# Graph attention layer with residual, ELU and layer normalisation

A Trainium2 kernel in raw Bass, and a series of changes to it. Each change is traced through the code, then its result is given.

Rows are handled in 16 superblocks of 512, and each superblock walks 4 groups of 2048 entity columns; a group is 10 items, "A" items of two 128-column tiles whose scores ACT starts in `z_a`, and "D" items of one tile that DVE starts in `z_d`. PE's `add_mask` adds the masked row shift onto those scores, ACT's `exponential` turns them into `probs_a` or `probs_d`, and PE's `weigh` accumulates them against `ent_aug` in one of two `acc` banks chosen by superblock parity. Ahead of time, DVE builds the masks, the row guard and `s_row` for the next superblock; `s_row` is spread by PE through the next `acc` bank, copied out by `keep_s`, and the bank is then zeroed by `clear_acc`. DVE also normalises the previous superblock, with a starting guess from GpSimd, which stores the result. Counting semaphores such as `z_masked`, `probs_made`, `probs_used` and `s_kept` order the engines.

## The reference

~~~python
import numpy as np
import jax
import jax.numpy as jnp
def _softmax(x, axis=-1):
    return jax.nn.softmax(x, axis=axis)
def _gelu(x):
    return jax.nn.gelu(x, approximate=True)
def _silu(x):
    return jax.nn.silu(x)
def _sigmoid(x):
    return jax.nn.sigmoid(x)
def _layernorm(x, axis=-1, eps=1e-5):
    m = jnp.mean(x, axis=axis, keepdims=True)
    v = jnp.var(x, axis=axis, keepdims=True)
    return (x - m) / jnp.sqrt(v + eps)
def _scatter_add(tgt, idx, src, axis=0):
    return tgt.at[idx].add(src)
def _segment_sum(src, seg, n):
    return jax.ops.segment_sum(src, seg, n)
kernel_name = 'mk_adj_resnorm_d1_adj_64_b69400'
def setup_inputs(seed: int = 0):
    np.random.seed(seed)
    _w = jnp.asarray
    def _rec_inputs():
        import jax
        import jax.numpy as jnp
        _gk = jax.random.key(seed)
        x = -9.806e-05 + 1 * jax.random.normal(jax.random.fold_in(_gk, 1), (8192, 64), jnp.float32)
        _a = jax.random.bernoulli(jax.random.fold_in(_gk, 2), 0.000488281, (8192, 8192))
        _a = jnp.logical_or(_a, jnp.swapaxes(_a, -1, -2))
        _a = jnp.logical_or(_a, jnp.eye(8192, dtype=bool))
        adj = _a.astype(jnp.int32)
        return x, adj
    x, adj = _rec_inputs()
    def _L0_gnn_setup():
        import jax, jax.numpy as jnp
        import numpy as np
        ALPHA = 0.2
        NEG_BIG = -9000000000000000.0
        key = jax.random.key(seed)
        k1, k2, k3, k4, k5 = jax.random.split(key, 5)
        N, M, F_in, F_out = (8192, 8192, 64, 64)
        item_embs = jax.random.normal(k1, (N, F_in), dtype=jnp.float32)
        entity_embs = jax.random.normal(k2, (M, F_in), dtype=jnp.float32)
        adj = jax.random.randint(k3, (N, M), 0, 2, dtype=jnp.int32)
        W = jax.random.normal(k4, (F_in, F_out), dtype=jnp.float32)
        a = jax.random.normal(k5, (2 * F_out, 1), dtype=jnp.float32)
        return {'item_embs': item_embs, 'entity_embs': entity_embs, 'adj': adj, 'W': W, 'a': a}
    _L0_gnn_all = _L0_gnn_setup()
    _L0_gnn_in = {k: v for k, v in _L0_gnn_all.items() if k in ('entity_embs', 'W', 'a', )}
    del _L0_gnn_all
    return {
        "x": x,
        "adj": adj,
        "L0_gnn_entity_embs": _L0_gnn_in["entity_embs"],
        "L0_gnn_W": _L0_gnn_in["W"],
        "L0_gnn_a": _L0_gnn_in["a"],
    }
def reference(x, adj, L0_gnn_entity_embs, L0_gnn_W, L0_gnn_a):
    import jax
    import jax.numpy as jnp
    def _L0_gnn_ref(item_embs, entity_embs, adj, W, a):
        import jax, jax.numpy as jnp
        import numpy as np
        ALPHA = 0.2
        NEG_BIG = -9000000000000000.0
        F_out = W.shape[1]
        Wh = item_embs @ W
        We = entity_embs @ W
        a1 = a[:F_out, 0]
        a2 = a[F_out:, 0]
        scores = (Wh @ a1)[:, None] + (We @ a2)[None, :]
        e = jnp.where(scores > 0, scores, ALPHA * scores)
        e = jnp.where(adj > 0, e, NEG_BIG)
        attention = jax.nn.softmax(e, axis=1)
        entity_emb_weighted = attention @ entity_embs
        h_prime = entity_emb_weighted + item_embs
        return jax.nn.elu(h_prime)
    x = _layernorm(x + _L0_gnn_ref(x, L0_gnn_entity_embs, adj, L0_gnn_W, L0_gnn_a), axis=-1)
    return x
_drawn_inputs = setup_inputs
def setup_inputs(seed=0):
    import zlib
    import numpy as np
    out = dict(_drawn_inputs(seed))
    spreads = {}
    factors = {}
    for name, (base, spread) in spreads.items():
        noise = np.random.default_rng([zlib.crc32(name.encode()), seed]).standard_normal(out[name].shape)
        drawn = base * np.exp(spread * noise) if base else spread * noise
        out[name] = jnp.asarray(drawn.astype(out[name].dtype))
    for name, factor in factors.items():
        out[name] = (out[name] * factor).astype(out[name].dtype)
    return out
~~~

## The kernel

This version passes the check below.

~~~python
from contextlib import ExitStack
import concourse.bass as bass
from concourse import mybir
ALU = mybir.AluOpType
ACT = mybir.ActivationFunctionType
AX_X = mybir.AxisListType.X
F32 = mybir.dt.float32
BF16 = mybir.dt.bfloat16
I32 = mybir.dt.int32
P = 128
ROWS_PER_SB = 512
RB = ROWS_PER_SB // P
GROUP_COLS = 2048
GT = GROUP_COLS // P
SLOTS = 6
EDGE = 2.0 ** -64
FROM_EDGE = 2.0 ** 64
NO_MAX = -3.0e38
ALPHA = 0.2
EPS = 1e-5
LEAD = 5
X_BUFS = 3
CYCLE = 3
ORDER = "ADADAADADA"
ITEMS = []
for _kind in ORDER:
    _first = sum(2 if k == "A" else 1 for k, _, _ in ITEMS)
    ITEMS.append((_kind, _first, sum(1 for k, _, _ in ITEMS if k == _kind)))
NI = len(ITEMS)
NA = ORDER.count("A")
ND = ORDER.count("D")
assert 2 * NA + ND == GT and NA % 2 == 0 and ND == RB
D_AT = [i for i, (k, _, _) in enumerate(ITEMS) if k == "D"]
SPREAD_S_AT, CLEAR_AT = 1, 8
def item_before(kind, nth, back):
    count = NA if kind == "A" else ND
    wrapped = (nth - back) % count
    where = [i for i, (k, _, q) in enumerate(ITEMS) if k == kind and q == wrapped][0]
    return where + NI * ((nth - back) // count)
def build_gat_layer(nc, x, adj, ent, W, a, out):
    N, M = adj.shape
    F = W.shape[0]
    FA = F + 1
    JT = M // P
    G = M // GROUP_COLS
    SB = N // ROWS_PER_SB
    assert W.shape[1] == F and N == SB * ROWS_PER_SB and M == G * GROUP_COLS
    with ExitStack() as ctx:
        def sb_t(name, shape, dt=F32):
            return ctx.enter_context(nc.sbuf_tensor(name, shape, dt))
        def sem(name):
            return ctx.enter_context(nc.semaphore(name))
        adj_in = sb_t("adj_in", [P, RB, GROUP_COLS], I32)
        mask = sb_t("mask", [P, SLOTS, RB, GROUP_COLS], BF16)
        t_row = sb_t("t_row", [P, M], BF16)
        ent_aug = sb_t("ent_aug", [P, JT, FA])
        probs_a = sb_t("probs_a", [P, 2, 2 * ROWS_PER_SB])
        probs_d = sb_t("probs_d", [P, 2, ROWS_PER_SB])
        s_row = sb_t("s_row", [P, 2, ROWS_PER_SB])
        x_sb = sb_t("x_sb", [P, X_BUFS, RB, F])
        t_col = sb_t("t_col", [P, JT])
        t_hi = sb_t("t_hi", [P, JT])
        t_lo = sb_t("t_lo", [P, JT])
        t_below = sb_t("t_below", [P, JT])
        t_ends_part = sb_t("t_ends_part", [P, 2])
        t_ends_col = sb_t("t_ends_col", [2, 1])
        t_ends_diag = sb_t("t_ends_diag", [2, 2])
        t_ends = sb_t("t_ends", [P, 2])
        t_ref = sb_t("t_ref", [P, 1])
        t_least = sb_t("t_least", [P, 1])
        t_shift = sb_t("t_shift", [P, 1])
        ident = sb_t("ident", [P, P])
        ident_bf = sb_t("ident_bf", [P, P], BF16)
        ones = sb_t("ones", [P, P])
        zeros_bf = sb_t("zeros_bf", [P, ROWS_PER_SB], BF16)
        w_in = sb_t("w_in", [F, F])
        w_t = sb_t("w_t", [F, F])
        a_in = sb_t("a_in", [F, 2])
        a_rep = sb_t("a_rep", [F, 2, P])
        wa = sb_t("wa", [P, 2, F])
        ent_sum = sb_t("ent_sum", [P, FA])
        diag = sb_t("diag", [P, 2, ROWS_PER_SB])
        v_diag = sb_t("v_diag", [P, 2, ROWS_PER_SB], BF16)
        s_col = sb_t("s_col", [P, RB])
        t_max_part = sb_t("t_max_part", [P, RB, G])
        t_max = sb_t("t_max", [P, RB])
        top = sb_t("top", [P, RB])
        guard = sb_t("guard", [P, RB])
        v_col = sb_t("v_col", [P, RB])
        no_edge = sb_t("no_edge", [P, 3, RB])
        dot_junk = sb_t("dot_junk", [P, RB, F])
        sums = sb_t("sums", [P, RB, FA])
        inv_den = sb_t("inv_den", [P, RB])
        h = sb_t("h", [P, RB, F])
        h_neg = sb_t("h_neg", [P, RB, F])
        y = sb_t("y", [P, RB, F])
        stat = sb_t("stat", [P, 6, RB])
        rstd_guess = sb_t("rstd_guess", [P, RB])
        minus_half = sb_t("minus_half", [P, RB])
        res = sb_t("res", [P, 2, RB, F])
        z_a = ctx.enter_context(nc.psum_tensor("z_a", [P, 2, 2 * ROWS_PER_SB], F32))
        z_d = ctx.enter_context(nc.psum_tensor("z_d", [P, 2, ROWS_PER_SB], F32))
        acc = ctx.enter_context(nc.psum_tensor("acc", [P, 2, 512], F32))
        small_in = sem("small_in")
        ent_in = sem("ent_in")
        x_in = sem("x_in")
        adj_arrived = [sem(f"adj_arrived{r}") for r in range(RB)]
        pool_done = sem("pool_done")
        consts_made = sem("consts_made")
        setup_pe = sem("setup_pe")
        setup_dve = sem("setup_dve")
        setup_self = sem("setup_self")
        t_diag_made = sem("t_diag_made")
        t_spread = sem("t_spread")
        t_row_made = sem("t_row_made")
        ent_summed = sem("ent_summed")
        banks_marked = sem("banks_marked")
        mask_made = sem("mask_made")
        max_made = sem("max_made")
        guard_made = sem("guard_made")
        s_spread = sem("s_spread")
        s_kept = sem("s_kept")
        s_made = sem("s_made")
        s_diag_made = sem("s_diag_made")
        guard_step = sem("guard_step")
        sums_step = sem("sums_step")
        center_step = sem("center_step")
        normalize_step = sem("normalize_step")
        var_made = sem("var_made")
        rstd_guessed = sem("rstd_guessed")
        z_a_written = sem("z_a_written")
        z_d_written = sem("z_d_written")
        z_masked = sem("z_masked")
        probs_made = sem("probs_made")
        probs_used = sem("probs_used")
        acc_done = sem("acc_done")
        acc_taken = sem("acc_taken")
        h_made = sem("h_made")
        elu_made = sem("elu_made")
        res_made = sem("res_made")
        out_done = sem("out_done")
        res_stored = sem("res_stored")
        x_tiles = x.rearrange("(s r p) f -> s p r f", r=RB, p=P)
        out_tiles = out.rearrange("(s r p) f -> s p r f", r=RB, p=P)
        scratch = mask[:, SLOTS - 1].bitcast(F32)
        scratch = scratch.rearrange("p r c -> p (r c)")[:, 0:JT * F].rearrange("p (t f) -> p t f", f=F)
        T_SPREADS = JT // RB
        assert (CYCLE * G) % SLOTS == 0 and CYCLE % X_BUFS == 0 and (SB - 4) % CYCLE == 0
        block = ctx.enter_context(nc.Block())
        def pick(tensor, index):
            names = " ".join("abc"[:len(tensor.shape) - 2])
            return tensor[:, bass.ds(index, 1)].rearrange(f"p o {names} -> p (o {names[0]}) {names[1:]}"
                                                          if names else "p o -> p o")
        def wait_apart(engine, *waits):
            values = [(signal, engine.to_reg(value)) for signal, value in waits]
            engine.wait_ge(pool_done, 3)
            for signal, value in values:
                engine.wait_ge(signal, value)
        @block.sync
        def _(sp):
            sp.dma_start(w_in[:], W).then_inc(small_in, 16)
            for c in range(2):
                sp.dma_start(a_in[:, c:c + 1], a[c * F:(c + 1) * F, :]).then_inc(small_in, 16)
            sp.dma_start(ent_aug[:, :, 0:F], ent.rearrange("(t p) f -> p t f", p=P)).then_inc(ent_in, 16)
            def load_group(s, g, fresh=False):
                n = s * G + g
                for r in range(RB):
                    if not fresh:
                        sp.wait_ge(max_made, n * RB + (r + 1 - RB))
                    sp.dma_start(adj_in[:, r, :],
                                 adj[bass.ds((s * RB + r) * P, P), bass.ds(g * GROUP_COLS, GROUP_COLS)]
                                 ).then_inc(adj_arrived[r], 16)
            def load_x(s):
                sp.dma_start(pick(x_sb, s % X_BUFS), x_tiles[bass.ds(s, 1)].rearrange("o p r f -> p (o r) f")
                             ).then_inc(x_in, 16)
            load_group(0, 0, fresh=True)
            sp.dma_start(x_sb[:, 0], x_tiles[0]).then_inc(x_in, 16)
            with sp.Fori(1, G) as g:
                load_group(0, g)
            with sp.Fori(1, X_BUFS) as s:
                with sp.Fori(0, G) as g:
                    load_group(s, g)
                wait_apart(sp, (x_in, s * 16))
                load_x(s)
            with sp.Fori(X_BUFS, SB) as s:
                with sp.Fori(0, G) as g:
                    load_group(s, g)
                wait_apart(sp, (x_in, s * 16), (res_made, s - (X_BUFS - 1)))
                load_x(s)
        @block.gpsimd
        def _(pool):
            nc.gpsimd.memset(ident[:], 0.0).then_inc(pool_done, 1)
            nc.gpsimd.memset(minus_half[:], -0.5).then_inc(pool_done, 1)
            pool.wait_ge(pool_done, 2)
            nc.gpsimd.affine_select(out=ident[:], in_=ident[:], compare_op=ALU.not_equal, fill=1.0, base=0,
                                    pattern=[[-1, P]], channel_multiplier=1).then_inc(pool_done, 1)
            pool.sem_inc(res_stored, 1)
            with pool.Fori(0, SB) as s:
                pool.wait_ge(var_made, s + 1)
                nc.gpsimd.tensor_tensor(rstd_guess[:], stat[:, 2, :], minus_half[:], ALU.pow
                                        ).then_inc(rstd_guessed, 1)
                pool.wait_ge(res_made, s + 1)
                pool.dma_start(out_tiles[bass.ds(s, 1)].rearrange("o p r f -> p (o r) f"),
                               pick(res, s % 2)).then_inc(out_done, 16)
                pool.wait_ge(out_done, s * 16 + 16)
                pool.sem_inc(res_stored, 1)
        @block.scalar
        def _(act):
            for q in range(T_SPREADS):
                act.wait_ge(t_spread, q + 1)
                nc.scalar.activation(t_row[:, q * ROWS_PER_SB:(q + 1) * ROWS_PER_SB], z_a[:, q % 2, 0:ROWS_PER_SB],
                                     ACT.Copy).then_inc(t_row_made, 1)
            def leaky(s, g, k):
                _, first, nth = ITEMS[k]
                n = s * G + g
                wait_apart(act, (probs_made, n * NI + (NI + item_before("A", nth, 2) + 1)))
                for u in range(2):
                    ins = nc.scalar.activation(z_a[:, nth % 2, u * ROWS_PER_SB:(u + 1) * ROWS_PER_SB],
                                               pick(s_row, s % 2), ACT.Relu,
                                               bias=t_hi[:, bass.ds(g * GT + (first + u), 1)])
                ins.then_inc(z_a_written, 1)
            def exponential(s, g, k):
                kind, first, nth = ITEMS[k]
                n = s * G + g
                wait_apart(act, (z_masked, n * NI + (SLOTS * NI + k + 1)),
                           (probs_used, n * NI + (NI + item_before(kind, nth, 2) + 1)))
                z, probs = (z_a, probs_a) if kind == "A" else (z_d, probs_d)
                for u in range(2 if kind == "A" else 1):
                    cols = slice(u * ROWS_PER_SB, (u + 1) * ROWS_PER_SB)
                    ins = nc.scalar.activation(probs[:, nth % 2, cols], z[:, nth % 2, cols], ACT.Exp,
                                               bias=t_lo[:, bass.ds(g * GT + (first + u), 1)])
                ins.then_inc(probs_made, 1)
            def group(s, g, following=None):
                for k in range(1, NI):
                    if ITEMS[k][0] == "A":
                        leaky(s, g, k)
                    exponential(s, g, k - 1)
                if following is not None:
                    leaky(*following, 0)
                exponential(s, g, NI - 1)
            def elu(s):
                act.wait_ge(h_made, s + 1)
                nc.scalar.activation(h_neg[:], h_neg[:], ACT.Exp).then_inc(elu_made, 1)
            def superblock(s, first=False, last=False):
                group(s, 0, (s, 1))
                if not first:
                    elu(s - 1)
                with act.Fori(1, G - 1) as g:
                    group(s, g, (s, g + 1))
                if last:
                    group(s, G - 1)
                else:
                    for k in range(1, NI):
                        if ITEMS[k][0] == "A":
                            leaky(s, G - 1, k)
                        exponential(s, G - 1, k - 1)
                    act.wait_ge(s_kept, s + 2)
                    leaky(s + 1, 0, 0)
                    exponential(s, G - 1, NI - 1)
            act.sem_inc(probs_made, NI)
            act.wait_ge(banks_marked, 1)
            act.wait_ge(s_kept, 1)
            leaky(0, 0, 0)
            superblock(0, first=True)
            with act.Fori(1, SB - 1) as s:
                superblock(s)
            superblock(SB - 1, last=True)
            elu(SB - 1)
        @block.tensor
        def _(pe):
            pe.wait_ge(small_in, 48)
            pe.wait_ge(consts_made, 1)
            pe.transpose(acc[0:F, 0, 0:F], w_in[:], ident[0:F, 0:F]).then_inc(setup_pe, 1)
            pe.wait_ge(setup_dve, 1)
            for c in range(2):
                mm = pe.matmul(acc[:, 0, c * F:(c + 1) * F], a_rep[:, c, :], w_t[:], start=True, stop=True)
            mm.then_inc(setup_pe, 1)
            pe.wait_ge(setup_dve, 4)
            pe.transpose(acc[0:2, 1, 0:P], t_ends_part[:], ident[:]).then_inc(setup_pe, 1)
            pe.wait_ge(setup_dve, 6)
            pe.matmul(acc[:, 1, 0:2], ones[0:2, :], t_ends_diag[:], start=True, stop=True).then_inc(setup_pe, 1)
            for q in range(T_SPREADS):
                pe.wait_ge(t_diag_made, q + 1)
                if q >= 2:
                    pe.wait_ge(t_row_made, q - 1)
                pe.matmul(z_a[:, q % 2, 0:ROWS_PER_SB], ones[:], diag[:, q % 2, :], start=True, stop=True
                          ).then_inc(t_spread, 1)
            for t in range(JT):
                mm = pe.matmul(acc[:, 0, 0:FA], ones[:], ent_aug[:, t, :], start=(t == 0), stop=(t == JT - 1))
            mm.then_inc(ent_summed, 1)
            pe.wait_ge(t_row_made, T_SPREADS)
            for half in range(2):
                for b in range(2):
                    pe.matmul(z_a[:, half, b * ROWS_PER_SB:(b + 1) * ROWS_PER_SB], zeros_bf[:, 0:P], zeros_bf[:],
                              start=True, stop=True)
                mm = pe.matmul(z_d[:, half, :], zeros_bf[:, 0:P], zeros_bf[:], start=True, stop=True)
            mm.then_inc(banks_marked, 1)
            def add_mask(s, g, k, parity):
                kind, first, nth = ITEMS[k]
                n = s * G + g
                if kind == "A":
                    pe.wait_ge(z_a_written, n * NA + (nth + 1))
                    banks = [z_a[:, nth % 2, 0:ROWS_PER_SB], z_a[:, nth % 2, ROWS_PER_SB:2 * ROWS_PER_SB]]
                else:
                    pe.wait_ge(z_d_written, n * ND + (nth + 1))
                    banks = [z_d[:, nth % 2, :]]
                slot = pick(mask, n % SLOTS)
                for u, z in enumerate(banks):
                    for r in range(RB):
                        mm = pe.matmul(z[:, r * P:(r + 1) * P], slot[:, r, (first + u) * P:(first + u + 1) * P],
                                       v_diag[:, parity, r * P:(r + 1) * P],
                                       start=False, stop=True, skip_group_check=True)
                mm.then_inc(z_masked, 1)
            def weigh(s, g, k, parity):
                kind, first, nth = ITEMS[k]
                n = s * G + g
                pe.wait_ge(probs_made, n * NI + (NI + k + 1))
                for u in range(2 if kind == "A" else 1):
                    for r in range(RB):
                        c = (u * RB + r) * P
                        lhs = probs_a[:, nth % 2, c:c + P] if kind == "A" else probs_d[:, nth % 2, c:c + P]
                        mm = pe.matmul(acc[:, parity, r * FA:(r + 1) * FA], lhs, pick(ent_aug, g * GT + (first + u)),
                                       start=False, stop=True, skip_group_check=True)
                mm.then_inc(probs_used, 1)
            def spread_s(s, parity):
                pe.wait_ge(s_diag_made, s + 1)
                pe.matmul(acc[:, parity, :], ones[:], diag[:, 0, :], start=True, stop=True).then_inc(s_spread, 1)
            def clear_acc(s, parity):
                pe.wait_ge(s_kept, s + 1)
                pe.matmul(acc[:, parity, 0:RB * FA], zeros_bf[:, 0:P], zeros_bf[:, 0:RB * FA], start=True, stop=True)
            def superblock(s, parity, last=False):
                with pe.Fori(0, G - 1) as g:
                    for k in range(1, NI):
                        add_mask(s, g, k, parity)
                        weigh(s, g, k - 1, parity)
                    add_mask(s, g + 1, 0, parity)
                    weigh(s, g, NI - 1, parity)
                for k in range(1, NI):
                    add_mask(s, G - 1, k, parity)
                    weigh(s, G - 1, k - 1, parity)
                    if not last and k == SPREAD_S_AT:
                        spread_s(s + 1, 1 - parity)
                    if not last and k == CLEAR_AT:
                        clear_acc(s + 1, 1 - parity)
                if not last:
                    pe.wait_ge(guard_made, s + 2)
                    add_mask(s + 1, 0, 0, 1 - parity)
                weigh(s, G - 1, NI - 1, parity)
            pe.sem_inc(z_masked, SLOTS * NI)
            pe.sem_inc(probs_used, NI)
            spread_s(0, 0)
            clear_acc(0, 0)
            pe.wait_ge(guard_made, 1)
            add_mask(0, 0, 0, 0)
            superblock(0, 0)
            with pe.Fori(1, SB - 1, 2) as s:
                superblock(s, 1)
                superblock(s + 1, 0)
            superblock(SB - 1, 1, last=True)
        @block.vector
        def _(dve):
            nc.vector.memset(ones[:], 1.0).then_inc(setup_self, 1)
            nc.vector.memset(zeros_bf[:], 0.0).then_inc(setup_self, 1)
            nc.vector.memset(ent_aug[:, :, F:FA], 1.0).then_inc(setup_self, 1)
            dve.wait_ge(pool_done, 3)
            nc.vector.tensor_copy(ident_bf[:], ident[:]).then_inc(setup_self, 1)
            dve.wait_ge(setup_self, 4)
            dve.sem_inc(consts_made, 1)
            dve.wait_ge(small_in, 48)
            for c in range(2):
                nc.vector.tensor_scalar(a_rep[:, c, :], ones[0:F, :], a_in[:, c:c + 1], None, ALU.mult
                                        ).then_inc(setup_self, 1)
            dve.wait_ge(setup_pe, 1)
            dve.wait_ge(setup_self, 6)
            nc.vector.tensor_copy(w_t[:], acc[0:F, 0, 0:F]).then_inc(setup_dve, 1)
            dve.wait_ge(setup_pe, 2)
            nc.vector.tensor_copy(wa[:].rearrange("p c f -> p (c f)"), acc[:, 0, 0:2 * F]).then_inc(setup_dve, 1)
            dve.wait_ge(ent_in, 16)
            dve.wait_ge(setup_dve, 2)
            nc.vector.tensor_tensor(scratch, ent_aug[:, :, 0:F],
                                    wa[:, 1:2, :].broadcast_to([P, JT, F]), ALU.mult).then_inc(setup_dve, 1)
            dve.wait_ge(setup_dve, 3)
            nc.vector.tensor_reduce(t_col[:], scratch, AX_X, ALU.add).then_inc(setup_self, 1)
            dve.wait_ge(setup_self, 7)
            nc.vector.tensor_scalar(t_hi[:], t_col[:], 1.0 - ALPHA, None, ALU.mult)
            nc.vector.tensor_scalar(t_below[:], t_col[:], -1.0, None, ALU.mult).then_inc(setup_self, 1)
            nc.vector.tensor_reduce(t_ends_part[:, 0:1], t_col[:], AX_X, ALU.max)
            dve.wait_ge(setup_self, 8)
            nc.vector.tensor_reduce(t_ends_part[:, 1:2], t_below[:], AX_X, ALU.max).then_inc(setup_dve, 1)
            dve.wait_ge(setup_pe, 3)
            nc.vector.tensor_reduce(t_ends_col[:], acc[0:2, 1, 0:P], AX_X, ALU.max).then_inc(setup_dve, 1)
            dve.wait_ge(setup_dve, 5)
            nc.vector.tensor_scalar(t_ends_diag[:], ident[0:2, 0:2], t_ends_col[:], None, ALU.mult
                                    ).then_inc(setup_dve, 1)
            dve.wait_ge(setup_pe, 4)
            nc.vector.tensor_copy(t_ends[:], acc[:, 1, 0:2]).then_inc(setup_self, 1)
            dve.wait_ge(setup_self, 9)
            nc.vector.tensor_scalar(t_ref[:], t_ends[:, 0:1], 1.0, None, ALU.add)
            nc.vector.tensor_scalar(t_shift[:], t_ends[:, 1:2], ALPHA, 1.0, ALU.mult, ALU.add).then_inc(setup_self, 1)
            dve.wait_ge(setup_self, 10)
            nc.vector.tensor_scalar(t_below[:], t_col[:], t_ref[:], None, ALU.subtract).then_inc(setup_self, 1)
            nc.vector.tensor_scalar(t_lo[:], t_col[:], ALPHA, t_shift[:], ALU.mult, ALU.add)
            nc.vector.tensor_tensor(t_least[:], t_ends[:, 1:2], t_ref[:], ALU.add).then_inc(setup_self, 1)
            dve.wait_ge(setup_self, 12)
            nc.vector.tensor_scalar(t_least[:], t_least[:], -EDGE, None, ALU.mult).then_inc(setup_self, 1)
            for q in range(T_SPREADS):
                if q >= 2:
                    dve.wait_ge(t_spread, q - 1)
                for c in range(RB):
                    ins = nc.vector.tensor_scalar(diag[:, q % 2, c * P:(c + 1) * P], ident[:],
                                                  t_below[:, RB * q + c:RB * q + c + 1], None, ALU.mult)
                ins.then_inc(t_diag_made, 1)
            dve.wait_ge(ent_summed, 1)
            nc.vector.tensor_copy(ent_sum[:], acc[:, 0, 0:FA]).then_inc(setup_self, 1)
            dve.wait_ge(setup_self, 14)
            dve.wait_ge(t_row_made, T_SPREADS)
            def make_mask(s, phase, g, r):
                n = s * G + g
                dve.wait_ge(adj_arrived[r], n * 16 + 16)
                dve.wait_ge(z_masked, n * NI + NI)
                nc.vector.tensor_scalar(mask[:, (phase * G + g) % SLOTS, r, :], adj_in[:, r, :], 0.0, EDGE,
                                        ALU.is_le, ALU.max).then_inc(mask_made, 1)
            def find_max(s, phase, g, r):
                wait_apart(dve, (mask_made, (s * G + g) * RB + (r + 1)))
                spent = adj_in[:, r, :].bitcast(BF16)[:, 0:GROUP_COLS]
                nc.vector.tensor_tensor_reduce(spent, mask[:, (phase * G + g) % SLOTS, r, :],
                                               t_row[:, g * GROUP_COLS:(g + 1) * GROUP_COLS],
                                               1.0, NO_MAX, ALU.mult, ALU.max,
                                               t_max_part[:, r, g:g + 1]).then_inc(max_made, 1)
            def leaky(s, g, nth, fresh=False):
                first = ITEMS[D_AT[nth]][1]
                if not fresh:
                    dve.wait_ge(probs_made, (s * G + g) * NI + (NI + item_before("D", nth, 2) + 1))
                nc.vector.tensor_scalar(z_d[:, nth % 2, :], pick(s_row, s % 2),
                                        t_hi[:, bass.ds(g * GT + first, 1)], 0.0, ALU.add, ALU.max
                                        ).then_inc(z_d_written, 1)
            def chain(signal, rounds_done, steps):
                taken = []
                def then(ins):
                    taken.append(1)
                    assert len(taken) <= steps
                    ins.then_inc(signal, 1)
                    dve.wait_ge(signal, rounds_done * steps + len(taken))
                return then
            def make_s(s, phase):
                wait_apart(dve, (x_in, s * 16 + 16))
                xs = x_sb[:, phase % X_BUFS]
                for r in range(RB):
                    ins = nc.vector.tensor_tensor_reduce(dot_junk[:, r, :], xs[:, r, :], wa[:, 0, :], 1.0, 0.0,
                                                         ALU.mult, ALU.add, s_col[:, r:r + 1])
                ins.then_inc(s_made, 1)
                dve.wait_ge(s_made, s + 1)
                for r in range(RB):
                    ins = nc.vector.tensor_scalar(diag[:, 0, r * P:(r + 1) * P], ident[:], s_col[:, r:r + 1],
                                                  1.0 - ALPHA, ALU.mult, ALU.mult)
                ins.then_inc(s_diag_made, 1)
            def make_guard(s):
                then = chain(guard_step, s, 6)
                dve.wait_ge(max_made, s * (G * RB) + G * RB)
                then(nc.vector.tensor_reduce(t_max[:], t_max_part[:], AX_X, ALU.max))
                nc.vector.tensor_scalar(pick(no_edge, s % 3), t_max[:], -0.5, None, ALU.is_lt)
                then(nc.vector.tensor_scalar(top[:], t_max[:], t_least[:], FROM_EDGE, ALU.max, ALU.mult))
                then(nc.vector.scalar_tensor_tensor(out=top[:], in0=top[:], scalar=t_ref[:], in1=s_col[:],
                                                    op0=ALU.add, op1=ALU.add))
                then(nc.vector.scalar_tensor_tensor(out=guard[:], in0=top[:], scalar=ALPHA, in1=top[:],
                                                    op0=ALU.mult, op1=ALU.max))
                then(nc.vector.scalar_tensor_tensor(out=v_col[:], in0=s_col[:], scalar=ALPHA, in1=guard[:],
                                                    op0=ALU.mult, op1=ALU.subtract))
                then(nc.vector.tensor_scalar(v_col[:], v_col[:], t_shift[:], -1.0, ALU.subtract, ALU.min))
                for r in range(RB):
                    ins = nc.vector.tensor_scalar(pick(v_diag, s % 2)[:, r * P:(r + 1) * P],
                                                  ident_bf[:], v_col[:, r:r + 1], FROM_EDGE, ALU.mult, ALU.mult)
                ins.then_inc(guard_made, 1)
            def keep_s(s):
                dve.wait_ge(s_spread, s + 1)
                nc.vector.tensor_copy(pick(s_row, s % 2), pick(acc, s % 2)).then_inc(s_kept, 1)
                dve.wait_ge(s_kept, s + 1)
            def take_sums(s):
                then = chain(sums_step, s, 2)
                xs = pick(x_sb, s % X_BUFS)
                ne = pick(no_edge, s % 3)
                acc_rb = pick(acc, s % 2)[:, 0:RB * FA].rearrange("p (r f) -> p r f", r=RB)
                dve.wait_ge(probs_used, s * (G * NI) + (G * NI + NI))
                for r in range(RB):
                    ins = nc.vector.scalar_tensor_tensor(out=sums[:, r, :], in0=ent_sum[:], scalar=ne[:, r:r + 1],
                                                         in1=acc_rb[:, r, :], op0=ALU.mult, op1=ALU.add)
                ins.then_inc(acc_taken, 1)
                dve.wait_ge(acc_taken, s + 1)
                then(nc.vector.reciprocal(inv_den[:], sums[:, :, F]))
                for r in range(RB):
                    ins = nc.vector.scalar_tensor_tensor(out=h[:, r, :], in0=sums[:, r, 0:F], scalar=inv_den[:, r:r + 1],
                                                         in1=xs[:, r, :], op0=ALU.mult, op1=ALU.add)
                then(ins)
                nc.vector.tensor_scalar(h_neg[:], h[:], 0.0, None, ALU.min).then_inc(h_made, 1)
            def center(s):
                then = chain(center_step, s, 6)
                xs = pick(x_sb, s % X_BUFS)
                mean, ss = stat[:, 0, :], stat[:, 1, :]
                then(nc.vector.tensor_scalar(y[:], h[:], 0.0, -1.0, ALU.max, ALU.add))
                then(nc.vector.tensor_tensor(y[:], y[:], xs, ALU.add))
                dve.wait_ge(elu_made, s + 1)
                then(nc.vector.tensor_tensor(y[:], y[:], h_neg[:], ALU.add))
                then(nc.vector.tensor_reduce(ss, y[:], AX_X, ALU.add))
                then(nc.vector.tensor_scalar(mean, ss, 1.0 / F, None, ALU.mult))
                for r in range(RB):
                    ins = nc.vector.tensor_scalar(y[:, r, :], y[:, r, :], mean[:, r:r + 1], None, ALU.subtract)
                then(ins)
            def normalize(s):
                then = chain(normalize_step, s, 5)
                ss, var, half, g2, rstd = (stat[:, q, :] for q in range(1, 6))
                for r in range(RB):
                    ins = nc.vector.tensor_tensor_reduce(dot_junk[:, r, :], y[:, r, :], y[:, r, :], 1.0, 0.0,
                                                         ALU.mult, ALU.add, ss[:, r:r + 1])
                then(ins)
                nc.vector.tensor_scalar(var, ss, 1.0 / F, EPS, ALU.mult, ALU.add).then_inc(var_made, 1)
                dve.wait_ge(rstd_guessed, s + 1)
                then(nc.vector.tensor_tensor(g2, rstd_guess[:], rstd_guess[:], ALU.mult))
                then(nc.vector.tensor_tensor(half, g2, var, ALU.mult))
                then(nc.vector.tensor_scalar(half, half, -0.5, 1.5, ALU.mult, ALU.add))
                then(nc.vector.tensor_tensor(rstd, half, rstd_guess[:], ALU.mult))
                dve.wait_ge(res_stored, s + 1)
                for r in range(RB):
                    ins = nc.vector.tensor_scalar(pick(res, s % 2)[:, r, :], y[:, r, :], rstd[:, r:r + 1], None, ALU.mult)
                ins.then_inc(res_made, 1)
            def group(s, g, made, extra, last=False):
                for r in range(RB):
                    if made:
                        make_mask(*made, r)
                    if r < RB - 2:
                        leaky(s, g, r + 2)
                    elif g < G - 1:
                        leaky(s, g + 1, r - (RB - 2))
                    elif not last:
                        leaky(s + 1, 0, r - (RB - 2))
                    if made:
                        find_max(*made, r)
                    for stage in extra.get((g, r), []):
                        stage()
            def superblock(s, phase, first=False, ahead=2):
                following = (phase + 1) % CYCLE
                extra = {}
                def at(g, r, stage):
                    extra.setdefault((g, r), []).append(stage)
                if not first:
                    at(0, 1, lambda: take_sums(s - 1))
                    at(1, 1, lambda: center(s - 1))
                    at(1, 3, lambda: normalize(s - 1))
                if ahead:
                    at(2, 1, lambda: make_s(s + 1, following))
                    at(2, 3, lambda: make_guard(s + 1))
                    at(3, 1, lambda: keep_s(s + 1))
                for g in range(G):
                    if g < G - 1:
                        made = (s + 1, following, g + 1) if ahead else None
                    else:
                        made = (s + 2, (phase + 2) % CYCLE, 0) if ahead > 1 else None
                    if first and g == 0:
                        group(s, g, (s + 1, following, 0), extra)
                        for r in range(RB):
                            make_mask(*made, r)
                            find_max(*made, r)
                    else:
                        group(s, g, made, extra, last=not ahead)
            for g in range(G):
                for r in range(RB):
                    make_mask(0, 0, g, r)
                    find_max(0, 0, g, r)
            make_s(0, 0)
            make_guard(0)
            keep_s(0)
            for nth in range(2):
                leaky(0, 0, nth, fresh=True)
            superblock(0, 0, first=True)
            with dve.Fori(1, SB - 3, CYCLE) as s:
                for c in range(CYCLE):
                    superblock(s + c, (1 + c) % CYCLE)
            superblock(SB - 3, (SB - 3) % CYCLE)
            superblock(SB - 2, (SB - 2) % CYCLE, ahead=1)
            superblock(SB - 1, (SB - 1) % CYCLE, ahead=0)
            take_sums(SB - 1)
            center(SB - 1)
            normalize(SB - 1)
def kernel(**inputs):
    import numpy as _np
    import concourse.bacc as _bacc
    from concourse.bass_utils import run_bass_kernel_spmd as _run
    names = ["x", "adj", "L0_gnn_entity_embs", "L0_gnn_W", "L0_gnn_a"]
    nc = _bacc.Bacc("TRN2", target_bir_lowering=False, num_devices=1)
    arrays, args = {}, []
    for name in names:
        v = _np.ascontiguousarray(inputs[name])
        arrays[f"in_{name}"] = v
        args.append(nc.dram_tensor(f"in_{name}", v.shape, mybir.dt.from_np(v.dtype), kind="ExternalInput").ap())
    out = nc.dram_tensor("out", inputs["x"].shape, F32, kind="ExternalOutput").ap()
    build_gat_layer(nc, *args, out)
    return _run(nc, [arrays], core_ids=[0]).results[0]["out"]
~~~

## The check

Each version is built for the chip and then run in the instruction-level simulator with its race detector on. The run must end, and the outputs must be finite and agree with the reference within bounds. A version can fail by a data race (a PSUM bank conflict among them), a semaphore race, a deadlock, NaN or inf, wrong values, a read of memory that it has not written, or a refusal by the build. The simulator fills memory that was never written with NaN and refuses most reads of bytes that still belong to an earlier tile.

## Change 1, to the kernel above

~~~diff
--- before.py
+++ after.py
@@ -30,8 +30,10 @@
 NA = ORDER.count("A")
 ND = ORDER.count("D")
 assert 2 * NA + ND == GT and NA % 2 == 0 and ND == RB
+A_AT = [i for i, (k, _, _) in enumerate(ITEMS) if k == "A"]
 D_AT = [i for i, (k, _, _) in enumerate(ITEMS) if k == "D"]
-SPREAD_S_AT, CLEAR_AT = 1, 8
+SPREAD_S_AT, CLEAR_AT = 0, 7
+AHEAD = 2
 def item_before(kind, nth, back):
     count = NA if kind == "A" else ND
     wrapped = (nth - back) % count
@@ -230,14 +232,17 @@
                     ins = nc.scalar.activation(probs[:, nth % 2, cols], z[:, nth % 2, cols], ACT.Exp,
                                                bias=t_lo[:, bass.ds(g * GT + (first + u), 1)])
                 ins.then_inc(probs_made, 1)
-            def group(s, g, following=None):
-                for k in range(1, NI):
+            def group(s, g, following=None, next_rows=False):
+                for k in range(NI):
                     if ITEMS[k][0] == "A":
-                        leaky(s, g, k)
-                    exponential(s, g, k - 1)
-                if following is not None:
-                    leaky(*following, 0)
-                exponential(s, g, NI - 1)
+                        nxt = [i for i in A_AT if i > k]
+                        if nxt:
+                            leaky(s, g, nxt[0])
+                        elif following is not None:
+                            if next_rows:
+                                act.wait_ge(s_kept, s + 2)
+                            leaky(*following, 0)
+                    exponential(s, g, k)
             def elu(s):
                 act.wait_ge(h_made, s + 1)
                 nc.scalar.activation(h_neg[:], h_neg[:], ACT.Exp).then_inc(elu_made, 1)
@@ -330,28 +335,31 @@
                 pe.matmul(acc[:, parity, 0:RB * FA], zeros_bf[:, 0:P], zeros_bf[:, 0:RB * FA], start=True, stop=True)
             def superblock(s, parity, last=False):
                 with pe.Fori(0, G - 1) as g:
-                    for k in range(1, NI):
-                        add_mask(s, g, k, parity)
-                        weigh(s, g, k - 1, parity)
-                    add_mask(s, g + 1, 0, parity)
-                    weigh(s, g, NI - 1, parity)
-                for k in range(1, NI):
-                    add_mask(s, G - 1, k, parity)
-                    weigh(s, G - 1, k - 1, parity)
+                    for k in range(NI):
+                        if k + AHEAD < NI:
+                            add_mask(s, g, k + AHEAD, parity)
+                        else:
+                            add_mask(s, g + 1, k + AHEAD - NI, parity)
+                        weigh(s, g, k, parity)
+                for k in range(NI):
+                    if k + AHEAD < NI:
+                        add_mask(s, G - 1, k + AHEAD, parity)
+                    elif not last:
+                        if k + AHEAD == NI:
+                            pe.wait_ge(guard_made, s + 2)
+                        add_mask(s + 1, 0, k + AHEAD - NI, 1 - parity)
+                    weigh(s, G - 1, k, parity)
                     if not last and k == SPREAD_S_AT:
                         spread_s(s + 1, 1 - parity)
                     if not last and k == CLEAR_AT:
                         clear_acc(s + 1, 1 - parity)
-                if not last:
-                    pe.wait_ge(guard_made, s + 2)
-                    add_mask(s + 1, 0, 0, 1 - parity)
-                weigh(s, G - 1, NI - 1, parity)
             pe.sem_inc(z_masked, SLOTS * NI)
             pe.sem_inc(probs_used, NI)
             spread_s(0, 0)
             clear_acc(0, 0)
             pe.wait_ge(guard_made, 1)
-            add_mask(0, 0, 0, 0)
+            for k in range(AHEAD):
+                add_mask(0, 0, k, 0)
             superblock(0, 0)
             with pe.Fori(1, SB - 1, 2) as s:
                 superblock(s, 1)
~~~

PE now runs `add_mask` two items ahead of `weigh`, ACT's `group` issues each `leaky` just before the exponential of the A item in front of it, and `spread_s` and `clear_acc` still follow `weigh` 0 and `weigh` 7. Two things are to be checked: whether ACT's unchanged last-group loop supplies `z_a_written` and `probs_made` without a circular wait against PE, and whether each early `leaky` overwrites a `z_a` half only after its `exponential` has read it.

In ACT's last-group loop, the `leaky` of an A item k follows `exponential` k-2. That exponential needs `z_masked` of item k-2 and `probs_used` of the second previous item of its kind, three or more items back (item 2 for item 5). PE issues `weigh` j before `add_mask` j+3, so both lie before `add_mask` k. The `weigh` k-3 ahead of `add_mask` k needs only an exponential issued earlier. At the tail, `s_kept` needs `spread_s(s + 1, 1 - parity)`, issued after `weigh` 0, and DVE's steps, which need exponentials through item 3. PE's `add_mask(s + 1, 0, 0, ...)` at k = 8 needs the `leaky` that ACT issues before `exponential` 9. Every wait points backwards.

`leaky` waits for `probs_made` at `n * NI + (NI + item_before("A", nth, 2) + 1)`, the exponential that read the same `nth % 2` half. In `group`, `leaky` of item 4 waits for n*10+11, which is item 0's; items 0 and 1 are already issued. `leaky` of the following item 0 waits for item 7, issued before k = 9. The half is read first.

Verdict: it passes the check.

Result: the version passed the check.

## Change 2, on top of change 1

~~~diff
--- before.py
+++ after.py
@@ -255,13 +255,7 @@
                 if last:
                     group(s, G - 1)
                 else:
-                    for k in range(1, NI):
-                        if ITEMS[k][0] == "A":
-                            leaky(s, G - 1, k)
-                        exponential(s, G - 1, k - 1)
-                    act.wait_ge(s_kept, s + 2)
-                    leaky(s + 1, 0, 0)
-                    exponential(s, G - 1, NI - 1)
+                    group(s, G - 1, (s + 1, 0), next_rows=True)
             act.sem_inc(probs_made, NI)
             act.wait_ge(banks_marked, 1)
             act.wait_ge(s_kept, 1)
~~~

ACT's hand-written loop for the last group of a superblock is replaced by `group(s, G - 1, (s + 1, 0), next_rows=True)`. Two things are to be checked: whether `leaky(s + 1, 0, 0)` is issued exactly once and only after `s_kept` reaches `s + 2`, and whether ACT's wait there can be met by `spread_s` and `keep_s` without needing `exponential(s, G - 1, NI - 1)`.

`A_AT` is [0, 2, 4, 5, 7, 9]. In `group`, the A items before 9 find a later one and issue `leaky` for 2, 4, 5, 7 and 9. Only k = 9 finds `nxt` empty; there `next_rows` puts `act.wait_ge(s_kept, s + 2)` directly before `leaky(*following, 0)`, which is `leaky(s + 1, 0, 0)`. The next superblock's group opens with item 2's `leaky`, so item 0 is written once. `s_kept` reaches `s + 2` with the copy in `keep_s(s + 1)` that fills the `s_row` half being read.

When ACT reaches that wait, exponentials 0 to 8 of group `G - 1` stand ahead of it. PE issues `spread_s(s + 1, 1 - parity)` after `weigh` 0, which needs exponential 0 and, before it, item 2's `leaky`, issued ahead of exponential 0. DVE places `keep_s` at (3, 1), behind its `leaky` for D items 6 and 8, which wait for exponentials 1 and 3. PE's `clear_acc` at k = 7 comes after `add_mask` 8 at k = 6, so exponential 8 is not held by it. Exponential 9 is not needed.

Verdict: it passes the check.

Result: the version passed the check.

## Change 3, to the kernel above

~~~diff
--- before.py
+++ after.py
@@ -30,8 +30,10 @@
 NA = ORDER.count("A")
 ND = ORDER.count("D")
 assert 2 * NA + ND == GT and NA % 2 == 0 and ND == RB
+A_AT = [i for i, (k, _, _) in enumerate(ITEMS) if k == "A"]
 D_AT = [i for i, (k, _, _) in enumerate(ITEMS) if k == "D"]
-SPREAD_S_AT, CLEAR_AT = 1, 8
+SPREAD_S_AT, CLEAR_AT = 0, 7
+AHEAD = 2
 def item_before(kind, nth, back):
     count = NA if kind == "A" else ND
     wrapped = (nth - back) % count
~~~

The change defines `A_AT` and `AHEAD` and sets `SPREAD_S_AT, CLEAR_AT` to 0 and 7, leaving the engine code as printed. Two things are to be checked: whether PE's last-group loop over `k` reaches `SPREAD_S_AT`, so that `s_spread` rises for `keep_s(s + 1)`, and whether `clear_acc` at `CLEAR_AT` runs after `s_kept` reaches `s + 2` and before the next superblock's first `weigh`.

PE's last-group loop is `for k in range(1, NI):`, so k takes 1 to 9. `SPREAD_S_AT` is 0, and `k == SPREAD_S_AT` holds for none of them. In `superblock(0, 0)` the call `spread_s(s + 1, 1 - parity)` is therefore skipped, and `s_spread` keeps the 1 that `spread_s(0, 0)` gave it.

`CLEAR_AT` is 7, which the loop does reach. `clear_acc(s + 1, 1 - parity)` stands after `weigh` of item 6 and before the next superblock's first `weigh`, which is the right position, and it starts with a wait for `s_kept` at 2. `keep_s(0)` raised that semaphore to 1; the second increment belongs to the copy in `keep_s(1)`.

The circle closes there. DVE stands in `keep_s(1)` at (3, 1) of superblock 0, waiting for `s_spread` at 2 with 1 present. PE stands in `clear_acc`, waiting for `s_kept` at 2 with 1 present. ACT stops at `exponential` 8, whose `add_mask` is queued behind PE's wait. GpSimd waits for `var_made` from `normalize(0)`, which DVE issues only in superblock 1. No engine can advance.

Verdict: it deadlocks.

Result: the version deadlocked.

~~~text
DeadlockException: Deadlock detected!
simulate(): machine quiescent with 44 timeline(s) still parked — deadlock:
  core 0 I-2857: parked on DeviceAcquire { device: Engine { engine: PE, component: WAIT_STAGE }, role: OTHER, parts: DeviceParts { mask: 65535, mode: 0 } }
  core 0 I-2857: parked on SemWait { wait: SyncWait { sync_type: semaphore, id: 121, ant_name: Some("s_kept"), wait_mode: sem_ge_imm, wait_value: Some(2), wait_reg: None }, receive_overhead_ns: 29 }
  core 0 I-2859: parked on DeviceAcquire { device: Engine { engine: PE, component: WAIT_STAGE }, role: OTHER, parts: DeviceParts { mask: 65535, mode: 0 } }
  core 0 I-2860: parked on DeviceAcquire { device: Engine { engine: PE, component: WAIT_STAGE }, role: OTHER, parts: DeviceParts { mask: 65535, mode: 0 } }
[cut]
~~~
